# A change to a kernel

A Trainium2 kernel in Tile. Each change is traced through the code before it is run; then its result is given, and at the end why.

## The kernel

This version passes the check below. Parts that the changes do not touch are left out, as marked.

~~~python
from contextlib import ExitStack
import concourse.bass as bass
import concourse.tile as tile
from concourse import mybir
from concourse.masks import make_identity, make_upper_triangular
from concourse._compat import with_exitstack
FP = mybir.dt.float32
I32 = mybir.dt.int32
BF = mybir.dt.bfloat16
AF = mybir.ActivationFunctionType
ALU = mybir.AluOpType
AX = mybir.AxisListType
@with_exitstack
def kernel_body(
    ctx: ExitStack,
    tc: tile.TileContext,
    x: bass.AP,
    w_qkva: bass.AP,
    gamma: bass.AP,
    router_w: bass.AP,
    w0: bass.AP,
    w1: bass.AP,
    wo: bass.AP,
    out: bass.AP,
):
    nc = tc.nc
    P = 128
    B, N, D = x.shape
    NE, _, H = w0.shape
    KC = D // P
    G, S = B, N
    CAP = (int(2.0 * S / NE) + 3) // 4 * 4
    NH = CAP // P
    U = 512
    UT = U // P
    UPG = S // U
    TPG = S // P
    NC_H = -(-H // P)
    HS = [min(P, H - c * P) for c in range(NC_H)]
    HF = H // P
    EPS = 1e-5
    GB = 2
    NB = G // GB
    T = GB * TPG
    UB = GB * UPG
    NS = -(-NC_H // 2)
    SW = [min(2 * P, H - s * 2 * P) for s in range(NS)]
    const = ctx.enter_context(tc.tile_pool(name="const", bufs=1))
    wpool = ctx.enter_context(tc.tile_pool(name="weights", bufs=8))
    pa = ctx.enter_context(tc.tile_pool(name="tokens", bufs=1))
    pg = ctx.enter_context(tc.tile_pool(name="gate", bufs=1))
    route = ctx.enter_context(tc.tile_pool(name="route", bufs=2))
    pb = ctx.enter_context(tc.tile_pool(name="experts", bufs=2))
    dram = ctx.enter_context(tc.tile_pool(name="dram", bufs=1, space=bass.MemoryType.DRAM))
    psum = ctx.enter_context(tc.tile_pool(name="psum", bufs=1, space=bass.MemoryType.PSUM))
    def bank(tag, name):
        return psum.tile([P, 512], FP, tag=tag, name=name, bufs=1)
    def ps_a(name):
        return bank("aside", name)
    turn = [0]
    def ps_first(name):
        turn[0] += 1
        return bank(("z", "y0", "pa", "y1", "pb", "y2", "y3")[turn[0] % 7], name)
    gam = const.tile([P, KC], FP, tag="gam", name="gam")
    nc.scalar.dma_start(gam, gamma.rearrange("(c p) -> p c", p=P))
    wr = const.tile([P, KC, NE], FP, tag="wr", name="wr")
    nc.scalar.dma_start(wr, router_w.rearrange("(c p) e -> p c e", p=P))
    wq_sb = [pb.tile([P, 3, D], FP, tag="xc", name=f"wq_{i}", bufs=2) for i in range(2)]
    def load_x(u):
        b, hf = divmod(u, UPG)
        t = pa.tile([P, UT, D], FP, tag="xt", name=f"xt{u}", bufs=4)
        nc.sync.dma_start(t, x[b, hf * U : (hf + 1) * U, :].rearrange("(i p) d -> p i d", p=P))
        return t
    def load_w(b, e, s):
        lo, w = s * 2 * P, SW[s]
        a = wpool.tile([P, 2, KC, 2 * P], FP, tag="w01", name=f"w01_{b}_{e}_{s}", bufs=7)
        nc.sync.dma_start(a[:, 0, :, :w], w0[e, :, lo : lo + w].rearrange("(k p) h -> p k h", p=P))
        nc.sync.dma_start(a[:, 1, :, :w], w1[e, :, lo : lo + w].rearrange("(k p) h -> p k h", p=P))
        return a
    def load_wo(b, e, s):
        lo, w = s * 2 * P, SW[s]
        o = wpool.tile([P, 2, D], FP, tag="wo", name=f"wo_{b}_{e}_{s}")
        if w == 2 * P:
            nc.sync.dma_start(o, wo[e, lo : lo + w, :].rearrange("(c p) d -> p c d", p=P))
        else:
            nc.sync.dma_start(o[:w, 0, :], wo[e, lo : lo + w, :])
        return o
# ... lines 88 to 95 left out
    ident = const.tile([P, P], FP, tag="ident", name="ident")
    make_identity(nc, ident)
    before = const.tile([P, P], FP, tag="before", name="before")
    make_upper_triangular(nc, before, val=1.0, diag=False)
    ones = const.tile([P, P], FP, tag="ones", name="ones")
    nc.gpsimd.memset(ones, 1.0)
    slots = const.tile([P, CAP], BF, tag="slots", name="slots")
    nc.gpsimd.iota(slots, pattern=[[1, CAP]], base=0, channel_multiplier=0,
                   allow_small_or_imprecise_dtypes=True)
    desc = const.tile([P, NE], FP, tag="desc", name="desc")
    nc.gpsimd.iota(desc, pattern=[[-1, NE]], base=NE, channel_multiplier=0,
                   allow_small_or_imprecise_dtypes=True)
    rows = const.tile([P, 2, TPG], FP, tag="rows", name="rows")
# ... lines 109 to 112 left out
    power = const.tile([P, 2, UT], FP, tag="power", name="power")
    nc.gpsimd.memset(power, -0.5)
    wT = const.tile([P, KC, 3 * D], FP, tag="wT", name="wT")
    for k in range(KC):
        for half in range(2):
            pw = ps_first(f"pw_{k}_{half}")
            for c in range(3):
                nc.tensor.transpose(
                    pw[:, c * P : (c + 1) * P],
                    wq_sb[half][:, c, k * P : (k + 1) * P],
                    ident,
                )
            nc.scalar.activation(
                wT[:, k, half * 3 * P : (half + 1) * 3 * P], pw[:, : 3 * P],
                AF.Copy, scale=gam[:, k : k + 1],
            )
    xn_d = [dram.tile([S, D], FP, tag=f"xn{g}", name=f"xn{g}") for g in range(G)]
    y_d = [dram.tile([NE * CAP, D], FP, tag=f"y{g}", name=f"y{g}") for g in range(G)]
    x1_d = [dram.tile([U, D], FP, tag=f"x1{u}", name=f"x1{u}") for u in range(G * UPG)]
    logits, gates, yrow, tok = {}, {}, {}, {}
    def moments(t, src, nm, half):
        if half == 0:
            t["st"] = pa.tile([P, UT, 6], FP, tag="bst", name=f"bst_{nm}", bufs=2)
            t["mv"] = pa.tile([P, UT, 2], FP, tag="bmv", name=f"bmv_{nm}", bufs=3)
        for i in range(half * UT // 2, (half + 1) * UT // 2):
            nc.vector.bn_stats(t["st"][:, i, :], src[:, i, :])
            nc.vector.bn_aggr(t["mv"][:, i, :], t["st"][:, i, :])
        if half == 1:
            k = 2 if nm[0] == "a" else 1
            r = t["r"] = pa.tile([P, k, UT], FP, tag=f"r{k}", name=f"r_{nm}", bufs=3)
            nc.gpsimd.tensor_scalar(r[:, 0, :], t["mv"][:, :, 1], EPS, None, ALU.add)
            if k == 2:
                nc.gpsimd.tensor_scalar(r[:, 1, :], t["mv"][:, :, 1], 1e-37, None, ALU.max)
            nc.gpsimd.tensor_tensor(r, r, power[:, :k, :], ALU.pow)
    def scale_rows(dst, src, mv, rs):
        for i in range(UT):
            nc.vector.tensor_scalar(
                dst[:, i, :], src[:, i, :], mv[:, i, 0:1], rs[:, i : i + 1],
                ALU.subtract, ALU.mult,
            )
    def to_channels(dst, src, k, nm, ps):
        pt = ps(f"pt_{nm}_{k}")
        for i in range(UT):
            nc.tensor.transpose(
                pt[:, i * P : (i + 1) * P], src[:, i, k * P : (k + 1) * P], ident
            )
        nc.scalar.copy(dst[:, k, :], pt)
    mid_front = []
    alone = [True]
    carry, last_choice = {}, {}
    def unit_steps(u, ps):
        b, hf = divmod(u, UPG)
        t = {}
        def first_moments(half):
            if half == 0:
                for later in (u, u + 1):
                    if later < G * UPG and later not in xts:
                        xts[later] = load_x(later)
            moments(t, xts[u], f"a{u}", half)
        def first_norm():
            r, mv = t["r"], t["mv"]
            sc = pa.tile([P, UT], FP, tag="sc", name=f"sc_{u}", bufs=2)
            nc.vector.scalar_tensor_tensor(
                sc, r[:, 0, :], 1e12 * float(D) ** 0.5, r[:, 1, :], ALU.mult, ALU.min
            )
            t["h"] = pa.tile([P, UT, D], FP, tag="h", name=f"h_{u}")
# ... lines 179 to 181 left out
            off = pa.tile([P, UT], FP, tag="off", name=f"off_{u}", bufs=2)
# ... lines 183 to 188 left out
        def h_channels(k):
            if k == 0:
                t["hT"] = pa.tile([P, KC, U], FP, tag="hT", name=f"hT_{u}", bufs=2)
            to_channels(t["hT"], t["h"], k, f"h{u}", ps)
        def project(c, nm):
            pp = ps(f"p{nm}_{u}_{c}")
            for k in range(KC):
                nc.tensor.matmul(
                    pp, lhsT=wT[:, k, c * P : (c + 1) * P], rhs=t["hT"][:, k, :],
                    start=(k == 0), stop=(k == KC - 1),
                )
            return pp
        def gate_a(c):
            ap = project(2 * KC + c, "a")
            at = pa.tile([P, U], FP, tag="at", name=f"at_{u}_{c}", bufs=2)
            nc.scalar.activation(at, ap, AF.Tanh, scale=0.5)
            i = nc.gpsimd.tensor_scalar(at, at, 0.5, 0.5, ALU.mult, ALU.add)
            if u == UB - 1:
                mid_front.append(i)
            t["at", c] = at
        def scan(c):
            kvp = project(KC + c, "kv")
            y = pa.tile([P, U], FP, tag=f"y{c}", name=f"y_{u}_{c}", bufs=2)
            first = 0.0 if hf == 0 else carry[c][:, U - 1 : U]
            nc.vector.tensor_tensor_scan(y, t["at", c], kvp, first, ALU.mult, ALU.add)
            carry[c] = y
        def mix(c):
            if c == 0:
                t["oT"] = pa.tile([P, KC, U], FP, tag="oT", name=f"oT_{u}")
            qp = project(c, "q")
            nc.vector.tensor_tensor(t["oT"][:, c, :], qp, carry[c], ALU.mult)
        def to_tokens(j):
            po = ps(f"po_{u}_{j}")
            for i in range(2):
                for c in range(KC):
                    nc.tensor.transpose(
                        po[:, i * D + c * P : i * D + (c + 1) * P],
                        t["oT"][:, c, (2 * j + i) * P : (2 * j + i + 1) * P],
                        ident,
                    )
            xs = xts[u][:, 2 * j : 2 * j + 2, :].rearrange("p i d -> p (i d)")
            nc.vector.tensor_tensor(xs, po, xs, ALU.add)
        def second_moments(half):
            if half == 0:
                nc.sync.dma_start(x1_d[u].rearrange("(i p) d -> p i d", p=P), xts[u])
            moments(t, xts[u], f"f{u}", half)
        def second_norm():
            xn = pa.tile([P, UT, D], FP, tag="xn", name=f"xn_{u}", bufs=1)
            scale_rows(xn, xts.pop(u), t["mv"], t["r"][:, 0, :])
            nc.sync.dma_start(
                xn_d[b][hf * U : (hf + 1) * U, :].rearrange("(i p) d -> p i d", p=P), xn
            )
            t["xn"] = xn
        def x_channels(k):
            if k == 0:
                t["xnT"] = pa.tile([P, KC, U], FP, tag="xnT", name=f"xnT_{u}")
            to_channels(t["xnT"], t["xn"], k, f"x{u}", ps)
        def router():
            blk, ub = divmod(u, UB)
            if ub == 0:
                logits[blk] = route.tile([P, T, NE], FP, tag="logits", name=f"logits{blk}", bufs=1)
# ... lines 250 to 261 left out
        def each(f):
            return [lambda c=c: f(c) for c in range(KC)]
# ... lines 264 to 268 left out
    def gate_steps(n):
        V = nc.vector
        tt = V.tensor_tensor
        v = {}
        def over_e(a):
            return a.unsqueeze(2).to_broadcast([P, T, NE])
        def ten(tag, shape):
            v[tag] = pg.tile(shape, FP, tag=tag, name=f"{tag}_{n}")
            return v[tag]
        def softmax():
            gates[n] = route.tile([P, 2, T], FP, tag="gates", name=f"gates{n}", bufs=3)
            yrow[n] = route.tile([P, 2, T], I32, tag="yrow", name=f"yrow{n}", bufs=3)
            tok[n] = route.tile([P, GB, NH, NE], I32, tag="tok", name=f"tok{n}", bufs=2)
            L = logits[n]
            raw = ten("raw", [P, T, NE])
            red = ten("red", [P, T])
            V.tensor_reduce(red, L, AX.X, ALU.max)
            tt(raw, L, over_e(red), ALU.subtract)
            nc.scalar.activation(raw, raw, AF.Exp)
        def softmax_sum():
            raw, red = v["raw"], v["red"]
            V.tensor_reduce(red, raw, AX.X, ALU.add)
            V.reciprocal(red, red)
            tt(raw, raw, over_e(red), ALU.mult)
# ... lines 293 to 308 left out
        def counts():
            m = v["m"]
            mg = m.rearrange("p r (g j) e -> p r g j e", g=GB)
            mc = ten("mc", [P, 2, GB, TPG + 1, NE])
            V.memset(mc[:, :, :, 0, :], 0.0)
            for j in range(TPG):
                tt(mc[:, :, :, j + 1, :], mc[:, :, :, j, :], mg[:, :, :, j, :], ALU.add)
            v["mc"] = mc
# ... lines 317 to 331 left out
        def places():
# ... lines 333 to 350 left out
            if n == NB - 1:
# ... lines 352 to 357 left out
                last_pos = route.tile([P, T], FP, tag="last_pos", name="last_pos", bufs=1)
                last_gate = route.tile([P, T], FP, tag="last_gate", name="last_gate", bufs=1)
# ... lines 360 to 367 left out
            tn = pg.tile([P, 2, T, 2, NE], BF, tag="tn", name=f"tn_{n}")
# ... lines 369 to 380 left out
        def one_hot(gl, part):
            pos = v["pos"]
            for q in range(part * 8, part * 8 + 8):
                r, j = divmod(q, TPG)
                t = gl * TPG + j
                at = pg.tile([P, CAP], BF, tag="oneh", name=f"oneh_{n}_{gl}_{q}", bufs=16)
                V.tensor_scalar(at, slots, pos[:, r, t : t + 1], None, ALU.is_equal)
                hot[gl, q] = at
        def tokens(gl):
# ... lines 390 to 402 left out
            td = pg.tile([P, NH, NE], FP, tag="td", name=f"td_{n}_{gl}")
# ... lines 404 to 410 left out
    def combine_steps(n):
        xs, rows_of, spare = {}, {}, []
        def spare_rows():
            r = []
            for pool, tag, k in ((pb, "xc", 2), (pa, "h", 1), (pa, "oT", 1), (pb, "yT", 1)):
                for i in range(k):
                    t = pool.tile([P, UT, D], FP, tag=tag, name=f"far_{tag}_{i}", bufs=k)
                    r += [t[:, q, :] for q in range(UT)]
            for tag in ("y0", "y1"):
                for i in range(2):
                    t = pa.tile([P, 2, D], FP, tag=tag, name=f"far_{tag}_{i}", bufs=2)
                    r += [t[:, q, :] for q in range(2)]
            return r + [
                pb.tile([P, D], FP, tag="yg", name=f"far_yg_{i}", bufs=4) for i in range(4)
            ]
        def fetch(u, i):
            b, hf = divmod(u, UPG)
            if i == 0:
                if n == NB - 1:
                    xs[u] = pa.tile([P, UT, D], FP, tag="xt", name=f"xc{u}", bufs=4)
                    late_rows[u] = xs[u]
                    if u == n * UB:
                        spare.extend(spare_rows())
                else:
                    xs[u] = pb.tile([P, UT, D], FP, tag="xc", name=f"xc{u}", bufs=2)
                nc.sync.dma_start(xs[u], x1_d[u].rearrange("(i p) d -> p i d", p=P))
            t = (u - n * UB) * UT + i
            n_rows = (NE - (n == NB - 1)) * CAP
            rows_of[u, i] = []
            for r in range(2):
                if n == NB - 1:
                    yg = spare.pop(0)
                else:
                    yg = pb.tile([P, D], FP, tag="yg", name=f"yg_{u}_{i}_{r}", bufs=4)
                nc.gpsimd.indirect_dma_start(
                    out=yg, out_offset=None, in_=y_d[b][:n_rows, :],
                    in_offset=bass.IndirectOffsetOnAxis(ap=yrow[n][:, r, t : t + 1], axis=0),
                )
                rows_of[u, i].append(yg)
        def add(u, i, vector=True):
            b, hf = divmod(u, UPG)
            t = (u - n * UB) * UT + i
            for r, yg in enumerate(rows_of.pop((u, i))):
                gate, row = gates[n][:, r, t : t + 1], xs[u][:, i, :]
                if vector:
                    nc.vector.scalar_tensor_tensor(row, yg, gate, row, ALU.mult, ALU.add)
                else:
                    nc.gpsimd.tensor_scalar(yg, yg, gate, None, ALU.mult)
                    nc.gpsimd.tensor_tensor(row, row, yg, ALU.add)
            if i == UT - 1 and n < NB - 1:
                nc.sync.dma_start(
                    out[b, hf * U : (hf + 1) * U, :].rearrange("(i p) d -> p i d", p=P),
                    xs.pop(u),
                )
        return [(lambda u=u, i=i: fetch(u, i), lambda u=u, i=i, **k: add(u, i, **k))
                for u in range(n * UB, (n + 1) * UB) for i in range(UT)]
    late_rows, places_of = {}, {}
    def last_expert_steps():
        lo = (NB - 1) * UB
        def by_token(u, j):
            at = pa.tile([P, 2, CAP], FP, tag="at", name=f"sent_{u}_{j}", bufs=2)
            for i in range(2):
                t = (u - lo) * UT + 2 * j + i
                nc.vector.tensor_scalar(
                    at[:, i, :], slots, last_choice["pos"][:, t : t + 1], last_choice["gate"][:, t : t + 1],
                    ALU.is_equal, ALU.mult,
                )
            places_of[u, j] = at
        def by_slot(u, j):
            if j == 0:
                places_of[u] = pa.tile(
                    [P, NH, U], FP, tag=("hT", "hT", "xn", "xnT")[u - lo], name=f"places_{u}",
                    bufs=(2, 2, 1, 1)[u - lo]
                )
            pt = ps_a(f"pt_s{u}_{j}")
            for i in range(2):
                for hh in range(NH):
                    nc.tensor.transpose(
                        pt[:, (hh * 2 + i) * P : (hh * 2 + i + 1) * P],
                        places_of[u, j][:, i, hh * P : (hh + 1) * P], ident,
                    )
            nc.scalar.copy(
                places_of[u][:, :, 2 * j * P : (2 * j + 2) * P],
                pt.rearrange("p (h s) -> p h s", h=NH),
            )
        return [f for u in range(lo, lo + UB) for j in range(2)
                for f in (lambda u=u, j=j: by_token(u, j), lambda u=u, j=j: by_slot(u, j))]
    def add_last_expert(u, ot):
        b, hf = divmod(u, UPG)
        for j in range(2):
            pc = bank(("z", "pa", "pb", "aside")[(2 * u + j) % 4], f"pc_{u}_{j}")
            for i in range(2):
                for hh in range(NH):
# ... lines 504 to 508 left out
            xs = late_rows[u][:, 2 * j : 2 * j + 2, :].rearrange("p i d -> p (i d)")
            nc.vector.tensor_tensor(xs, pc, xs, ALU.add)
            r0 = hf * U + j * 2 * P
            nc.sync.dma_start(
                out[b, r0 : r0 + 2 * P, :].rearrange("(i p) d -> p i d", p=P),
                late_rows[u][:, 2 * j : 2 * j + 2, :],
            )
    units = [(n, e) for n in range(NB) for e in range(NE)]
    sets = [(n, e, s) for n, e in units for s in range(NS)]
    w01, wos, sums, inputs, cols, tbs = {}, {}, {}, {}, {}, {}
    def gather_unit(n, e):
        xs = []
        for q in range(GB * NH):
            gl, hh = divmod(q, NH)
            xg = pb.tile([P, D], FP, tag="xg", name=f"xg_{n}_{e}_{q}", bufs=4)
            nc.gpsimd.indirect_dma_start(
                out=xg, out_offset=None, in_=xn_d[n * GB + gl][:, :],
                in_offset=bass.IndirectOffsetOnAxis(ap=tok[n][:, gl, hh, e : e + 1], axis=0),
            )
            xs.append(xg)
        inputs[n, e] = xs
    def input_channels(n, e, k):
        if k == 0:
            cols[n, e] = pb.tile([P, KC, GB, CAP], FP, tag="xT", name=f"xT_{n}_{e}")
        pt = ps_a(f"px_{n}_{e}_{k}")
        for q in range(UT):
            nc.tensor.transpose(
                pt[:, q * P : (q + 1) * P], inputs[n, e][q][:, k * P : (k + 1) * P], ident
            )
        nc.vector.tensor_copy(cols[n, e][:, k, :, :].rearrange("p g s -> p (g s)"), pt)
    def column_sums(n, e, half):
        xT = cols[n, e]
        b11, b12, b21, b22 = xT[:, 0, 0], xT[:, 0, 1], xT[:, 1, 0], xT[:, 1, 1]
        if half == 0:
            tbs[n, e] = pb.tile([P, 4, CAP], FP, tag="tb", name=f"tb_{n}_{e}")
        tb = tbs[n, e]
        t1, t2, t3, t4 = (tb[:, i, :] for i in range(4))
        V = nc.vector
        if half == 0:
            V.tensor_tensor(t1, b12, b11, ALU.subtract)
            V.tensor_tensor(t2, b22, t1, ALU.subtract)
            return
        V.tensor_tensor(t3, b22, b12, ALU.subtract)
        V.tensor_tensor(t4, b21, t2, ALU.subtract)
        cols[n, e] = b11, b21, b22, t1, t2, t3, t4
    def row_sums(j):
        n, e, s = sets[j]
        w = SW[s]
        (a11, a12), (a21, a22) = [[w01[j][:, r, k, :w] for k in range(KC)] for r in range(2)]
        sb = pb.tile([P, 4, 2 * P], FP, tag="sb", name=f"sb_{n}_{e}_{s}")
        s1, s2, s3, s4 = (sb[:, i, :w] for i in range(4))
        eng = nc.vector if j >= len(sets) - NS + 2 else nc.gpsimd
        eng.tensor_tensor(s1, a21, a22, ALU.add)
        eng.tensor_tensor(s2, s1, a11, ALU.subtract)
        eng.tensor_tensor(s3, a11, a21, ALU.subtract)
        eng.tensor_tensor(s4, a12, s2, ALU.subtract)
        sums[j] = a11, a12, a22, s1, s2, s3, s4
    osums, osums_of = {}, set()
    def plain(n, e):
        return n == NB - 1 and e >= NE - 2
    def out_sums(j):
        n, e, s = sets[j]
        if s == NS - 1 or plain(n, e):
            return
        a11, a12, a21, a22 = [
            wos[j][:, k, i * P : (i + 1) * P] for i in range(2) for k in range(2)
        ]
        so = pb.tile([P, 4, P], FP, tag="so", name=f"so_{n}_{e}_{s}", bufs=2)
        s1, s2, s3, s4 = (so[:, i, :] for i in range(4))
        eng = nc.gpsimd
        eng.tensor_tensor(s1, a21, a22, ALU.add)
        eng.tensor_tensor(s2, s1, a11, ALU.subtract)
        eng.tensor_tensor(s3, a11, a21, ALU.subtract)
        eng.tensor_tensor(s4, a12, s2, ALU.subtract)
        osums[j] = a11, a12, a22, s1, s2, s3, s4
        osums_of.add(j)
    class Set:
        def __init__(self, j):
            self.j = j
            self.n, self.e, self.s = sets[j]
            self.nq = min(2, NC_H - 2 * self.s)
            self.hs = HS[2 * self.s]
            self.wide = slice(0, self.nq * CAP)
            self.a = sums.pop(j)
            self.b = cols[self.n, self.e]
        def mm(self, ps, a, b, first):
            hs = self.hs
            for i in range(self.nq):
                nc.tensor.matmul(
                    ps[:hs, i * CAP : (i + 1) * CAP], lhsT=a[:, i * hs : (i + 1) * hs], rhs=b,
                    start=first and i == 0, stop=True, skip_group_check=True,
                )
        def ten(self, tag, nm, bufs):
            t = pb.tile([P, 2 * CAP], FP, tag=tag, name=f"{nm}_{self.n}_{self.e}_{self.s}", bufs=bufs)
            return t[: self.hs, self.wide]
        def cut(self, ps):
            return ps[: self.hs, self.wide]
    ys = {}
    def keep_output(n, e, gl, ps):
        ot = pb.tile([P, NH, D], FP, tag="ot", name=f"ot_{n}_{e}_{gl}")
        nc.scalar.copy(ot.rearrange("p h d -> p (h d)"), ps)
        if (n, e) == units[-1]:
            ys[gl] = ot
            return
        nc.sync.dma_start(
            y_d[n * GB + gl][e * CAP : (e + 1) * CAP, :].rearrange("(h p) d -> p h d", p=P), ot
        )
    def outputs(st, part):
        gl, hh = divmod(part, 2)
        n, e, s, hs = st.n, st.e, st.s, st.hs
        if part % 2 == 0 and s == 0:
            ys[n, e, gl] = bank(f"y{gl}", f"py_{n}_{e}_{gl}")
        po = ys[n, e, gl]
        for i in range(st.nq):
            nc.tensor.matmul(
                po[:, hh * D : (hh + 1) * D],
                lhsT=st.hid[:hs, gl, i, hh * P : (hh + 1) * P], rhs=wos[st.j][:hs, i, :],
                start=(s == 0 and hh == 0 and i == 0), stop=True, skip_group_check=True,
            )
        if part % 2 == 1 and s == NS - 1:
            keep_output(n, e, gl, ys.pop((n, e, gl)))
    ACC = {"p1": (0, 0), "p6": (0, 1), "p2": (1, 0), "p3": (1, 1), "p7": (2, 0), "p5": (2, 1),
           "p4": (3, 0), "x": (3, 1)}
    def add_product(st, name, lhsT, rhs):
        n, e = st.n, st.e
        i, half = ACC[name]
        fresh = (n, e, i) not in ys
        if fresh:
            ys[n, e, i] = bank(f"y{i}", f"acc_{n}_{e}_{i}")
        nc.tensor.matmul(
            ys[n, e, i][:, half * CAP : (half + 1) * CAP], lhsT=lhsT, rhs=rhs,
            start=fresh, stop=True, skip_group_check=True,
        )
    def hid_sums(st):
        b11, b12, b21, b22 = [st.hid[:, g, k, :] for k in range(2) for g in range(2)]
        tw = pb.tile([P, 4, CAP], FP, tag="tw", name=f"tw_{st.n}_{st.e}_{st.s}", bufs=1)
        t1, t2, t3, t4 = (tw[:, i, :] for i in range(4))
        V = nc.vector
        V.tensor_tensor(t1, b12, b11, ALU.subtract)
        V.tensor_tensor(t2, b22, t1, ALU.subtract)
        V.tensor_tensor(t3, b22, b12, ALU.subtract)
        V.tensor_tensor(t4, b21, t2, ALU.subtract)
        st.t = t1, t2, t3, t4
    def out_work(st):
        if st is None:
            return [], [], []
        parts = [lambda q=q: outputs(st, q) for q in range(4)]
        if plain(st.n, st.e):
            return parts[:2], [], parts[2:]
        if st.s == NS - 1:
            def one(name, g, i):
                hs = st.hs
                add_product(st, name, wos[st.j][:hs, 0, i * P : (i + 1) * P], st.hid[:hs, g, 0, :])
            return (
                [lambda: one("p2", 0, 0), lambda: one("p3", 0, 1)],
                [lambda: one("p4", 1, 0), lambda: one("x", 1, 1)], [],
            )
        a11, a12, a22, s1, s2, s3, s4 = osums.pop(st.j)
        b11, b21, b22 = st.hid[:, 0, 0, :], st.hid[:, 0, 1, :], st.hid[:, 1, 1, :]
        def prod(name):
            t1, t2, t3, t4 = st.t if name in ("p5", "p6", "p7", "p3") else [None] * 4
            add_product(st, name, *{
                "p1": (a11, b11), "p2": (a12, b21), "p6": (s2, t2), "p5": (s1, t1),
                "p7": (s3, t3), "p4": (s4, b22), "p3": (a22, t4),
            }[name])
        f = {k: (lambda k=k: prod(k)) for k in ACC if k != "x"}
        early = [f["p1"], f["p2"]]
        late = [f["p6"], f["p7"], f["p5"], f["p3"], f["p4"]]
        if st.s == 0:
            return [], [], early + late
        return early, [], late
    yts = {}
    def join_outputs(st):
        n, e = st.n, st.e
        V = nc.vector
        acc = {k: ys[n, e, i] for k, (i, half) in ACC.items()}
        halves = [acc[k].rearrange("p (h s) -> p h s", h=2) for k in ("p1", "p2", "p7", "p4")]
        u = pb.tile([P, 3, CAP], FP, tag="u", name=f"u_{n}_{e}", bufs=1)
        yt = pb.tile([P, 2, GB, CAP], FP, tag="yT", name=f"yT_{n}_{e}", bufs=1)
        nc.scalar.copy(u[:, 0, :], halves[0][:, 0, :])
        V.tensor_tensor(u[:, 1, :], u[:, 0, :], halves[0][:, 1, :], ALU.add)
        V.tensor_tensor(u[:, 2, :], u[:, 1, :], halves[2][:, 0, :], ALU.add)
        V.tensor_tensor(yt[:, :, 0, :], u[:, 0::2, :], halves[1], ALU.add)
        V.tensor_tensor(
            yt[:, :, 1, :], u[:, 1:3, :],
            halves[2][:, 1:2, :].to_broadcast([P, 2, CAP]), ALU.add,
        )
        V.tensor_tensor(yt[:, :, 1, :], yt[:, :, 1, :], halves[3], ALU.add)
        for i in range(4):
            ys.pop((n, e, i))
        yts[n, e] = yt
    def output_rows(n, e, gl):
        pt = ps_a(f"pt_y{n}_{e}_{gl}")
        for hh in range(NH):
            for i in range(2):
                nc.tensor.transpose(
                    pt[:, hh * D + i * P : hh * D + (i + 1) * P],
                    yts[n, e][:, i, gl, hh * P : (hh + 1) * P], ident,
                )
        keep_output(n, e, gl, pt)
    def first_sum(st):
        st.c12 = st.ten("cg", "c12", 3)
        nc.vector.tensor_tensor(st.c12, st.snap1, st.cut(st.pb), ALU.add)
    def first_gate(st):
        nc.scalar.activation(st.c12, st.c12, AF.Gelu_apprx_tanh)
    def second_gate(st):
        h22 = st.h2[: st.hs, 1, st.wide]
        nc.vector.tensor_tensor(h22, h22, st.c12, ALU.mult)
    def run_set(j, last, pump, between):
        V, A = nc.vector, nc.scalar
        st = Set(j)
        a11, a12, a22, s1, s2, s3, s4 = st.a
        b11, b21, b22, t1, t2, t3, t4 = st.b
        nm = f"{st.n}_{st.e}_{st.s}"
        z, p_a, p_b = bank("z", f"z_{nm}"), bank("pa", f"pa_{nm}"), bank("pb", f"pb_{nm}")
        st.pb = p_b
        st.hid = pb.tile([P, GB, 2, CAP], FP, tag="hid", name=f"hid_{nm}", bufs=3)
        st.h2 = st.hid.rearrange("p g c s -> p g (c s)")
        zz = st.cut(z)
        early, middle, late = out_work(last)
        st.mm(z, a11, b11, True)
        snap0 = st.ten("snap", "sn0", 4)
        A.copy(snap0, zz)
        if last:
            first_gate(last)
        st.mm(p_a, a12, b21, True)
        c11 = st.ten("cg", "c11", 3)
        V.tensor_tensor(c11, snap0, st.cut(p_a), ALU.add)
        if last:
            second_gate(last)
        for f in early:
            f()
        st.mm(z, s2, t2, False)
        st.snap1 = st.ten("snap", "sn1", 4)
        A.copy(st.snap1, zz)
        A.activation(c11, c11, AF.Gelu_apprx_tanh)
        if last and last.j in osums_of:
            hid_sums(last)
        st.mm(p_b, s1, t1, True)
        between()
        st.mm(z, s3, t3, False)
        snap2 = st.ten("snap", "sn2", 4)
        A.copy(snap2, zz)
        V.tensor_tensor(st.h2[: st.hs, 1, st.wide], snap2, st.cut(p_b), ALU.add)
        for f in middle:
            f()
        pump()
        for f in late[:-4]:
            f()
        st.mm(z, a22, t4, False)
        V.tensor_tensor(st.h2[: st.hs, 0, st.wide], zz, c11, ALU.mult)
        for f in late[-4:]:
            f()
        st.mm(p_b, s4, b22, False)
        first_sum(st)
        if last and last.s == NS - 1 and not plain(last.n, last.e):
            join_outputs(last)
        pump()
        return st
    def blend(*lists):
        order = [((i + 0.5) / len(a), k, f) for k, a in enumerate(lists) for i, f in enumerate(a)]
        return [f for _, _, f in sorted(order, key=lambda x: x[:2])]
    def token_steps(banks):
        parts = {u: unit_steps(u, banks) for u in range(G * UPG)}
        lists, steps, gate = [], list(parts[0][0]), []
        for u in range(G * UPG + 1):
            now = []
            if u < G * UPG:
                now.append(parts[u][1])
            if u > 0 and u != UB:
                now.append(parts[u - 1][2])
            if u + 1 < G * UPG:
                now.append(parts[u + 1][0])
            if u == UB:
                lists.append(steps + parts[u - 1][2] + gate_steps(0))
                steps = []
            if gate:
                now.append(gate)
            steps += blend(*now)
            if gate or u == UB + 1:
                lists.append(steps)
                steps, gate = [], []
            if u > UB and u % UB == 0:
                gate = gate_steps(u // UB - 1)
        lists.append(steps + gate)
        return lists
    AHEAD = 6
    def load_set(j):
        if j < len(sets):
            w01[j] = load_w(*sets[j])
    def load_out(j):
        if j < len(sets):
            wos[j] = load_wo(*sets[j])
    token_work = token_steps(lambda name: ps_first(name) if alone[0] else ps_a(name))
    with tc.manual_schedule(engines={mybir.EngineType.SP}):
        for j in range(AHEAD):
            load_set(j)
            load_out(j)
        for f in token_work[0]:
            f()
        gather_unit(0, 0)
        for k in range(KC):
            input_channels(0, 0, k)
        for half in range(2):
            column_sums(0, 0, half)
        with tc.issue_after(mid_front[0].ins):
            row_sums(0)
        for f in token_work[1]:
            f()
    alone[0] = False
    PUMPS = 2 * NE * NS
    with tc.manual_schedule():
        last, late = None, [[] for _ in range(UB)]
        for n in range(NB):
            plan = {}
            if n + 1 < NB:
                steps = token_work[n + 2]
                for i, f in enumerate(steps):
                    plan.setdefault(i * (PUMPS - 8) // len(steps), []).append(f)
                plan.setdefault(PUMPS - 7, []).append(lambda n=n: gather_unit(n + 1, 0))
            if n > 0:
                for i, (fetch, add) in enumerate(combine_steps(n - 1)):
                    plan.setdefault(9 + 5 * i, []).append(fetch)
                    plan.setdefault(min(11 + 5 * i, PUMPS - 1), []).append(add)
            if n == NB - 1:
                for i, f in enumerate(last_expert_steps()):
                    plan.setdefault(8 + 2 * i, []).append(f)
                for i, (fetch, add) in enumerate(combine_steps(n)):
                    k = PUMPS - 2 * NS + 2 + i * 10 // 16
                    plan.setdefault(k, []).append(fetch)
                    if k + 5 < PUMPS - 2:
                        plan.setdefault(k + 5, []).append(add)
                    else:
                        late[i // UT].append(add)
            at = [0]
            def pump():
                for f in plan.pop(at[0], []):
                    f()
                j, half = at[0] // 2 + n * NE * NS, at[0] % 2
                e, s = at[0] // (2 * NS), j % NS
                nxt = (n, e + 1) if e + 1 < NE else (n + 1, 0)
                if nxt in units:
                    if half == 0 and s == 0 and e + 1 < NE:
                        gather_unit(*nxt)
                    if s == (4, 5)[1 - half]:
                        column_sums(*nxt, 1 - half)
                at[0] += 1
            def between():
                q = at[0] // 2
                e, s = q // NS, q % NS
                nxt = (n, e + 1) if e + 1 < NE else (n + 1, 0)
                if s in (3, 4) and nxt in units:
                    input_channels(*nxt, s - 3)
                before = (n, e - 1) if e > 0 else (n - 1, NE - 1)
                if s in (1, 2) and before in yts:
                    output_rows(*before, s - 1)
                    if s == 2:
                        yts.pop(before)
            for j in range(n * NE * NS, (n + 1) * NE * NS):
                if j + 1 < len(sets):
                    row_sums(j + 1)
                out_sums(j)
                st = run_set(j, last, pump, between)
                load_set(j + AHEAD)
                load_out(j + AHEAD)
                last = st
        first_gate(last)
        second_gate(last)
        for part in range(4):
            outputs(last, part)
        for i, u in enumerate(range((NB - 1) * UB, NB * UB)):
            for q, f in enumerate(late[i]):
                f(vector=q % 2 == 0)
            add_last_expert(u, ys[u // UPG - (NB - 1) * GB])
_INS = ['L0_attn_x', 'L0_attn_w_qkva', 'L0_attn_gamma', 'L0_ffn_router_w',
        'L0_ffn_w0_kernel', 'L0_ffn_w1_kernel', 'L0_ffn_wo_kernel']
_OUTS = [((8, 1024, 256), 'float32')]
def kernel(**inputs):
# ... lines 887 to 893 left out
    for name in _INS:
        a = _np.ascontiguousarray(inputs[name])
        arrays[f"in_{name}_dram"] = a
        args.append(nc.dram_tensor(f"in_{name}_dram", a.shape, _mybir.dt.from_np(a.dtype), kind="ExternalInput").ap())
    for i, (shape, dtype) in enumerate(_OUTS):
        dt = _mybir.dt.from_np(_np.dtype(dtype))
        args.append(nc.dram_tensor(f"out_{i}_dram", shape, dt, kind="ExternalOutput").ap())
    with _tile.TileContext(nc) as tc:
        kernel_body(tc, *args)
    r = _run(nc, [arrays], core_ids=[0])
    got = tuple(r.results[0][f"out_{i}_dram"] for i in range(len(_OUTS)))
    return got[0]
~~~

## The check

Each version is built for the chip and then run in the instruction-level simulator with its race detector on. The run must end, and the outputs must be finite and agree with the reference within bounds. A version can fail by a data race, a semaphore race, a deadlock, NaN or inf, wrong values, a read of memory that it has not written, or a refusal by the build. The simulator fills memory that was never written with NaN and refuses most reads of bytes that still belong to an earlier tile. Tile gives a tile its slot at its first write; tiles of one tag take their slots in the order in which the code first writes them, while other ready work may be reordered; a deadlock over slots is found when the kernel is built. The race detector takes semaphore waits and drains, with what follows from them, as order. Queue order serves between TensorE's matmuls and transposes, except in the row-tile case below; on another engine it does not order a compute instruction's write after an earlier compute instruction's read, whatever the distance. It also counts as data races, when nothing orders them, two engines on one PSUM bank and 32-partition quadrant, reads included; two matmuls from different row tiles of one tiling mode into one bank and quadrant; and two Pool instructions in which different Q7 cores both read or both write the same 16 partitions, the cores being counted from each operand's start partition. A wait on an engine's compute instruction covers its earlier compute instructions. Most reads of SBUF or PSUM bytes last written under another tensor's name are refused, padding included.

## Change 1, to the kernel above

~~~diff
--- before.py
+++ after.py
@@ -46,7 +46,7 @@
     NS = -(-NC_H // 2)
     SW = [min(2 * P, H - s * 2 * P) for s in range(NS)]
     const = ctx.enter_context(tc.tile_pool(name="const", bufs=1))
-    wpool = ctx.enter_context(tc.tile_pool(name="weights", bufs=8))
+    wpool = ctx.enter_context(tc.tile_pool(name="weights", bufs=7))
     pa = ctx.enter_context(tc.tile_pool(name="tokens", bufs=1))
     pg = ctx.enter_context(tc.tile_pool(name="gate", bufs=1))
     route = ctx.enter_context(tc.tile_pool(name="route", bufs=2))
@@ -73,7 +73,7 @@
         return t
     def load_w(b, e, s):
         lo, w = s * 2 * P, SW[s]
-        a = wpool.tile([P, 2, KC, 2 * P], FP, tag="w01", name=f"w01_{b}_{e}_{s}", bufs=7)
+        a = wpool.tile([P, 2, KC, 2 * P], FP, tag="w01", name=f"w01_{b}_{e}_{s}", bufs=6)
         nc.sync.dma_start(a[:, 0, :, :w], w0[e, :, lo : lo + w].rearrange("(k p) h -> p k h", p=P))
         nc.sync.dma_start(a[:, 1, :, :w], w1[e, :, lo : lo + w].rearrange("(k p) h -> p k h", p=P))
         return a
@@ -535,20 +535,19 @@
             nc.tensor.transpose(
                 pt[:, q * P : (q + 1) * P], inputs[n, e][q][:, k * P : (k + 1) * P], ident
             )
-        nc.vector.tensor_copy(cols[n, e][:, k, :, :].rearrange("p g s -> p (g s)"), pt)
+        nc.scalar.copy(cols[n, e][:, k, :, :].rearrange("p g s -> p (g s)"), pt)
     def column_sums(n, e, half):
         xT = cols[n, e]
         b11, b12, b21, b22 = xT[:, 0, 0], xT[:, 0, 1], xT[:, 1, 0], xT[:, 1, 1]
         if half == 0:
             tbs[n, e] = pb.tile([P, 4, CAP], FP, tag="tb", name=f"tb_{n}_{e}")
         tb = tbs[n, e]
-        t1, t2, t3, t4 = (tb[:, i, :] for i in range(4))
+        t1, t3, t2, t4 = (tb[:, i, :] for i in range(4))
         V = nc.vector
         if half == 0:
-            V.tensor_tensor(t1, b12, b11, ALU.subtract)
-            V.tensor_tensor(t2, b22, t1, ALU.subtract)
+            V.tensor_tensor(tb[:, :2, :], xT[:, :, 1], xT[:, 0], ALU.subtract)
             return
-        V.tensor_tensor(t3, b22, b12, ALU.subtract)
+        V.tensor_tensor(t2, b22, t1, ALU.subtract)
         V.tensor_tensor(t4, b21, t2, ALU.subtract)
         cols[n, e] = b11, b21, b22, t1, t2, t3, t4
     def row_sums(j):
@@ -563,7 +562,7 @@
         eng.tensor_tensor(s3, a11, a21, ALU.subtract)
         eng.tensor_tensor(s4, a12, s2, ALU.subtract)
         sums[j] = a11, a12, a22, s1, s2, s3, s4
-    osums, osums_of = {}, set()
+    osums = {}
     def plain(n, e):
         return n == NB - 1 and e >= NE - 2
     def out_sums(j):
@@ -581,7 +580,6 @@
         eng.tensor_tensor(s3, a11, a21, ALU.subtract)
         eng.tensor_tensor(s4, a12, s2, ALU.subtract)
         osums[j] = a11, a12, a22, s1, s2, s3, s4
-        osums_of.add(j)
     class Set:
         def __init__(self, j):
             self.j = j
@@ -639,55 +637,46 @@
             ys[n, e, i][:, half * CAP : (half + 1) * CAP], lhsT=lhsT, rhs=rhs,
             start=fresh, stop=True, skip_group_check=True,
         )
-    def hid_sums(st):
+    def hid_sums(st, half):
         b11, b12, b21, b22 = [st.hid[:, g, k, :] for k in range(2) for g in range(2)]
-        tw = pb.tile([P, 4, CAP], FP, tag="tw", name=f"tw_{st.n}_{st.e}_{st.s}", bufs=1)
-        t1, t2, t3, t4 = (tw[:, i, :] for i in range(4))
         V = nc.vector
-        V.tensor_tensor(t1, b12, b11, ALU.subtract)
+        if half == 0:
+            st.tw = pb.tile([P, 4, CAP], FP, tag="tw", name=f"tw_{st.n}_{st.e}_{st.s}", bufs=2)
+            V.tensor_tensor(st.tw[:, :2, :], st.hid[:, 1], st.hid[:, :, 0], ALU.subtract)
+            return
+        t1, t3, t2, t4 = (st.tw[:, i, :] for i in range(4))
         V.tensor_tensor(t2, b22, t1, ALU.subtract)
-        V.tensor_tensor(t3, b22, b12, ALU.subtract)
         V.tensor_tensor(t4, b21, t2, ALU.subtract)
         st.t = t1, t2, t3, t4
     def out_work(st):
-        if st is None:
-            return [], [], []
-        parts = [lambda q=q: outputs(st, q) for q in range(4)]
         if plain(st.n, st.e):
-            return parts[:2], [], parts[2:]
+            return [lambda q=q: outputs(st, q) for q in range(4)]
         if st.s == NS - 1:
             def one(name, g, i):
                 hs = st.hs
                 add_product(st, name, wos[st.j][:hs, 0, i * P : (i + 1) * P], st.hid[:hs, g, 0, :])
-            return (
-                [lambda: one("p2", 0, 0), lambda: one("p3", 0, 1)],
-                [lambda: one("p4", 1, 0), lambda: one("x", 1, 1)], [],
-            )
+            return [lambda: one("p2", 0, 0), lambda: one("p3", 0, 1),
+                    lambda: one("p4", 1, 0), lambda: one("x", 1, 1)]
         a11, a12, a22, s1, s2, s3, s4 = osums.pop(st.j)
         b11, b21, b22 = st.hid[:, 0, 0, :], st.hid[:, 0, 1, :], st.hid[:, 1, 1, :]
-        def prod(name):
-            t1, t2, t3, t4 = st.t if name in ("p5", "p6", "p7", "p3") else [None] * 4
-            add_product(st, name, *{
-                "p1": (a11, b11), "p2": (a12, b21), "p6": (s2, t2), "p5": (s1, t1),
-                "p7": (s3, t3), "p4": (s4, b22), "p3": (a22, t4),
-            }[name])
-        f = {k: (lambda k=k: prod(k)) for k in ACC if k != "x"}
-        early = [f["p1"], f["p2"]]
-        late = [f["p6"], f["p7"], f["p5"], f["p3"], f["p4"]]
-        if st.s == 0:
-            return [], [], early + late
-        return early, [], late
+        t1, t2, t3, t4 = st.t
+        return [lambda p=p: add_product(st, *p) for p in (
+            ("p1", a11, b11), ("p2", a12, b21), ("p4", s4, b22), ("p7", s3, t3),
+            ("p6", s2, t2), ("p5", s1, t1), ("p3", a22, t4),
+        )]
     yts = {}
-    def join_outputs(st):
-        n, e = st.n, st.e
+    def join_outputs(n, e, part):
         V = nc.vector
         acc = {k: ys[n, e, i] for k, (i, half) in ACC.items()}
         halves = [acc[k].rearrange("p (h s) -> p h s", h=2) for k in ("p1", "p2", "p7", "p4")]
-        u = pb.tile([P, 3, CAP], FP, tag="u", name=f"u_{n}_{e}", bufs=1)
+        if part == 0:
+            u = yts["u"] = pb.tile([P, 3, CAP], FP, tag="u", name=f"u_{n}_{e}", bufs=1)
+            nc.scalar.copy(u[:, 0, :], halves[0][:, 0, :])
+            V.tensor_tensor(u[:, 1, :], u[:, 0, :], halves[0][:, 1, :], ALU.add)
+            V.tensor_tensor(u[:, 2, :], u[:, 1, :], halves[2][:, 0, :], ALU.add)
+            return
+        u = yts.pop("u")
         yt = pb.tile([P, 2, GB, CAP], FP, tag="yT", name=f"yT_{n}_{e}", bufs=1)
-        nc.scalar.copy(u[:, 0, :], halves[0][:, 0, :])
-        V.tensor_tensor(u[:, 1, :], u[:, 0, :], halves[0][:, 1, :], ALU.add)
-        V.tensor_tensor(u[:, 2, :], u[:, 1, :], halves[2][:, 0, :], ALU.add)
         V.tensor_tensor(yt[:, :, 0, :], u[:, 0::2, :], halves[1], ALU.add)
         V.tensor_tensor(
             yt[:, :, 1, :], u[:, 1:3, :],
@@ -714,7 +703,7 @@
     def second_gate(st):
         h22 = st.h2[: st.hs, 1, st.wide]
         nc.vector.tensor_tensor(h22, h22, st.c12, ALU.mult)
-    def run_set(j, last, pump, between):
+    def run_set(j, last, due, pump, between):
         V, A = nc.vector, nc.scalar
         st = Set(j)
         a11, a12, a22, s1, s2, s3, s4 = st.a
@@ -725,44 +714,54 @@
         st.hid = pb.tile([P, GB, 2, CAP], FP, tag="hid", name=f"hid_{nm}", bufs=3)
         st.h2 = st.hid.rearrange("p g c s -> p g (c s)")
         zz = st.cut(z)
-        early, middle, late = out_work(last)
+        work = [f for o in due for f in out_work(o)]
+        summed = last and last.s < NS - 1 and not plain(last.n, last.e)
+        joined = units[units.index((st.n, st.e)) - 1] if st.s == 1 and j > NS else None
+        if joined and plain(*joined):
+            joined = None
+        def products(share):
+            for _ in range(min(len(work), share)):
+                work.pop(0)()
+        more = 2 * (len(due) > 1)
         st.mm(z, a11, b11, True)
         snap0 = st.ten("snap", "sn0", 4)
         A.copy(snap0, zz)
         if last:
             first_gate(last)
+        products(2 + more)
         st.mm(p_a, a12, b21, True)
         c11 = st.ten("cg", "c11", 3)
         V.tensor_tensor(c11, snap0, st.cut(p_a), ALU.add)
         if last:
             second_gate(last)
-        for f in early:
-            f()
+        if joined:
+            products(2)
         st.mm(z, s2, t2, False)
         st.snap1 = st.ten("snap", "sn1", 4)
         A.copy(st.snap1, zz)
         A.activation(c11, c11, AF.Gelu_apprx_tanh)
-        if last and last.j in osums_of:
-            hid_sums(last)
+        products(1 + more)
+        if joined:
+            join_outputs(*joined, 0)
         st.mm(p_b, s1, t1, True)
-        between()
+        pump()
         st.mm(z, s3, t3, False)
         snap2 = st.ten("snap", "sn2", 4)
         A.copy(snap2, zz)
         V.tensor_tensor(st.h2[: st.hs, 1, st.wide], snap2, st.cut(p_b), ALU.add)
-        for f in middle:
-            f()
-        pump()
-        for f in late[:-4]:
-            f()
+        if summed:
+            hid_sums(last, 0)
+        products(2)
+        between()
         st.mm(z, a22, t4, False)
         V.tensor_tensor(st.h2[: st.hs, 0, st.wide], zz, c11, ALU.mult)
-        for f in late[-4:]:
-            f()
+        products(8)
         st.mm(p_b, s4, b22, False)
         first_sum(st)
-        if last and last.s == NS - 1 and not plain(last.n, last.e):
-            join_outputs(last)
+        if summed:
+            hid_sums(last, 1)
+        if joined:
+            join_outputs(*joined, 1)
         pump()
         return st
     def blend(*lists):
@@ -792,7 +791,7 @@
                 gate = gate_steps(u // UB - 1)
         lists.append(steps + gate)
         return lists
-    AHEAD = 6
+    AHEAD = 5
     def load_set(j):
         if j < len(sets):
             w01[j] = load_w(*sets[j])
@@ -816,9 +815,13 @@
         for f in token_work[1]:
             f()
     alone[0] = False
+    def due_in(st):
+        if plain(st.n, st.e):
+            return max(st.j + 1, len(sets) - 2 * NS + 2)
+        return st.j + 2
     PUMPS = 2 * NE * NS
     with tc.manual_schedule():
-        last, late = None, [[] for _ in range(UB)]
+        last, pending, late = None, [], [[] for _ in range(UB)]
         for n in range(NB):
             plan = {}
             if n + 1 < NB:
@@ -828,8 +831,8 @@
                 plan.setdefault(PUMPS - 7, []).append(lambda n=n: gather_unit(n + 1, 0))
             if n > 0:
                 for i, (fetch, add) in enumerate(combine_steps(n - 1)):
-                    plan.setdefault(9 + 5 * i, []).append(fetch)
-                    plan.setdefault(min(11 + 5 * i, PUMPS - 1), []).append(add)
+                    plan.setdefault(13 + 5 * i, []).append(fetch)
+                    plan.setdefault(min(15 + 5 * i, PUMPS - 1), []).append(add)
             if n == NB - 1:
                 for i, f in enumerate(last_expert_steps()):
                     plan.setdefault(8 + 2 * i, []).append(f)
@@ -860,22 +863,26 @@
                 if s in (3, 4) and nxt in units:
                     input_channels(*nxt, s - 3)
                 before = (n, e - 1) if e > 0 else (n - 1, NE - 1)
-                if s in (1, 2) and before in yts:
-                    output_rows(*before, s - 1)
-                    if s == 2:
+                if s in (2, 5) and before in yts:
+                    output_rows(*before, s // 5)
+                    if s == 5:
                         yts.pop(before)
             for j in range(n * NE * NS, (n + 1) * NE * NS):
                 if j + 1 < len(sets):
                     row_sums(j + 1)
-                out_sums(j)
-                st = run_set(j, last, pump, between)
+                if j > 0:
+                    out_sums(j - 1)
+                due = [o for o in pending if due_in(o) <= j]
+                pending = pending[len(due):]
+                last = run_set(j, last, due, pump, between)
+                pending.append(last)
                 load_set(j + AHEAD)
                 load_out(j + AHEAD)
-                last = st
         first_gate(last)
         second_gate(last)
-        for part in range(4):
-            outputs(last, part)
+        for o in pending:
+            for part in range(4):
+                outputs(o, part)
         for i, u in enumerate(range((NB - 1) * UB, NB * UB)):
             for q, f in enumerate(late[i]):
                 f(vector=q % 2 == 0)
~~~

### Trace

1. The hunks, in order.
- `wpool` goes from 8 to 7 bufs, which sizes tag `wo`.
- `w01` goes from 7 to 6 bufs.
- The PSUM copy in `input_channels` moves to ScalarE. `column_sums` merges t1 and t3.
- `osums_of` is dropped (two hunks).
- `hid_sums` is split in halves and `tw` goes from 1 to 2 bufs. `out_work` returns one list. `join_outputs` is split in two parts (`u`, `yT`, banks y0 to y3).
- `run_set` takes `due`. `pump` and `between` swap places. The join moves to s=1.
- `AHEAD` goes from 6 to 5.
- `due_in` and `pending` are added.
- Combine `fetch` and `add` move four pumps later (tags `xc`, `yg`).
- `output_rows` moves to s=2 and s=5. `out_sums` runs one set later. The tail runs over `pending`.

2. Constants. D=256 gives KC=2. The 512-wide copy into `(g s)` gives CAP=256, so NE=8 and NH=2. NB=4, UB=4, UT=4. The code tests `s == 5`, and the last fetch at `PUMPS - 2 * NS + 2 + 9` must lie below PUMPS, so NS≥6; the trace takes NS=6, PUMPS=96. A block has 48 sets; j below is local to the block.

3. Merged sums. `xT[:, :, 1]` is (b12, b22) and `xT[:, 0]` is (b11, b12), so slots 0 and 1 hold b12−b11 and b22−b12, matching `t1, t3, t2, t4`. `st.hid[:, 1]` is (b12, b22) and `st.hid[:, :, 0]` is (b11, b12), with the same result. All inputs are SBUF from partition 0. ScalarE may read PSUM, and the output is fp32.

4. Swapped `pump` and `between`. `between` now sees `at[0]` = 2q+1, and `// 2` still gives q. `input_channels` runs at s=3 and s=4, ahead of the second pump of s=4, where `column_sums(.., 0)` reads both k. `gather_unit(n + 1, 0)` at pump 89 is in s=2, before s=3.

5. Are the product inputs ready? A set j that is not plain is due at j+2. `out_sums(j)` is called before run j+1. Both `hid_sums` halves run in j+1 after `second_gate(last)`, so `st.t` exists. Slots:
- `so` (2): j−1 is written while j−2 is read.
- `tw` (2): the same pattern.
- `hid` (3): j, j−1 and j−2 are live.
- After run j, `w01` holds j+1 to j+5 in six slots.
- `wo` holds j−1 to j+5, seven of seven. The slot taken belonged to j−2, last read in run j.
SBUF changes by −4 −2 +4 KiB, a net fall.

6. Accumulation banks. At s=2 the order p1, p2, p4, p7 opens y0, y1, y3, y2 with `start=fresh`. The Trainium skill, "PSUM — Partial Sum Buffer", states that the first flag clears the written bits of the whole bank, so p6, p5, p3 and later `x` overwrite on first touch. At s=1 the four `one` products of the previous unit are issued by `products(2 + more)` and `if joined: products(2)`. Part 0 reads p1, p6 and p7, finished at s=0. Part 1 pops the banks before s=2 reopens them. `j > NS` excludes j=1 and admits j=7.

7. Plain experts of the last block. Sets 36 to 41 are due at 38, 38, 39, 40, 41, 42, and set 35 at 37. The order is monotone, so `pending[len(due):]` drops the right entries.
- At j=38 the first four products belong to set 36; those of set 37 follow `second_gate`.
- At j=39, `products(2)` precedes `second_gate(last)`. Does it read ungated data? Parts 0 and 1 have gl=0, and the gate writes `h2[:, 1]`, so it does not.
- Expert 6 is stored in run 42 (pumps 84 and 85), before the first fetch at 86.
- The tail finds only set 47.

8. `y_d` for block n−1. The last `output_rows` is in `between` of s=5, after pump 10, and the first fetch is at pump 13. `yT` (1 slot) is read at s=5 and rewritten at the next s=1. For expert 5 of the last block that read comes before `far_yT` is written.

9. Overlap of the two combines at n=3. Before the change the last fetch of block 2 was at 9+75=84 and its add at 86. That add was entered in `plan` ahead of the block-3 fetch at k=86. Now they sit at 88 and 90.
- `xc11` (tag `xc`, `bufs=2`) is written at pump 73. It is released only by the store `xs.pop(u)` in the add at pump 90.
- `spare_rows` begins with `(pb, "xc", 2)`: rows 0 to 3 are `far_xc_0` and rows 4 to 7 are `far_xc_1`. Each fetch pops two rows.
- k = 86 + i·10//16 gives 86, 86, 87, 87, 88 for i = 0 to 4.
- Pump 86: `far_xc_0` takes the slot of `xc10`, released at pump 70.
- Pump 87: i=2 first writes `far_xc_1` by `nc.gpsimd.indirect_dma_start`. Both slots are held.

10. Can either slot come free before that write?
- `xc11` needs the VectorE add at pump 90. That add reads `yg_11_3_*`, written by the GpSimd gathers of pump 88, which the code places after the blocked gather of pump 87 on the same queue.
- `far_xc_0` needs its adds at k+5=91. They are on VectorE behind the add of pump 90.
The Trainium skill, "PSUM — Partial Sum Buffer", states that the VectorE and GpSimd queues are strict FIFO. This region is inside `with tc.manual_schedule():`. With the code's order kept, the cycle is: the gather at 87 waits for the store at 90, which waits for the add at 90, which waits for the gather at 88, which waits for the gather at 87.

11. The escape. The cycle breaks only if the pump-88 gathers are moved ahead of the pump-87 gather. Their `yg` slots are free, because `far_yg` (rows 28 to 31) is first written at pumps 94 and 95. Whether `manual_schedule` allows that move is left open here. In the order as written, a third live `xc` tile is asked of two slots from pump 87 to pump 90.

12. Remaining places. For n=1 and n=2 there are no spare rows. `xc` and `yg` alternate fetch and add two pumps apart, ending at 90, below 96. The bodies of `router`, `tokens` and `add_last_expert` are partly left out and untouched by the diff.

13. Weighing. Arithmetic, flags and the resized tags close in steps 3 to 8. The one open fault is the `xc` shortage in step 9, caused by `13 + 5 * i` and `15 + 5 * i`. It is certain if the manual order is kept, and a deadlock over slots is found at build, before any simulated fault. A pass would need the scheduler to reorder the GpSimd gathers. The version is expected to fail by deadlock.

Verdict before the run: it deadlocks (chance of passing: 20 in 100).

### Result

The version deadlocked.

~~~text
DeadlockException: Deadlock detected!
Tile far_xc_1_15898 (needed by I-15939, InstDMACopy from kernel.py::445) is waiting for a slot of tag 'xc' of pool 'experts' (bufs=2); all of that tag's slots are held by far_xc_0_15897, xc11_15477.
If the tiles on a line above must be live at the same time, raise bufs= for their tag or give some of them another tag.
  line 908, in kernel: with _tile.TileContext(nc) as tc:
~~~

## Trying a fix

Steps 9 and 10 found it: far_xc_1 asks for tag xc (bufs=2) at pump 87 while far_xc_0 and xc11 hold both slots until pumps 91 and 90. A repair must finish block 2's adds before pump 86, yet keep the first fetch at 13.

~~~diff
--- before.py
+++ after.py
@@ -832,6 +832,6 @@
             if n > 0:
                 for i, (fetch, add) in enumerate(combine_steps(n - 1)):
-                    plan.setdefault(13 + 5 * i, []).append(fetch)
-                    plan.setdefault(min(15 + 5 * i, PUMPS - 1), []).append(add)
+                    plan.setdefault(13 + 14 * i // 3, []).append(fetch)
+                    plan.setdefault(min(15 + 14 * i // 3, PUMPS - 1), []).append(add)
             if n == NB - 1:
                 for i, f in enumerate(last_expert_steps()):
~~~

The last fetch falls at 13 + 70 = 83 and its add and store at 85, so xc11 is released before the first far tile at 86. Fetches stay four or five pumps apart and each add two later, so yg never holds more than two live tiles. No space is added. The remaining risk is a race or wrong value in the reworked products or join, which the build deadlock would have hidden. Chance of passing: 83 in 100.

The patched version passed the check.

The run confirms that the shortage is gone; the patched version was not run on a chip. The patch cures the fault, giving up the five-pump spacing and part of the late delay. "must finish block 2's adds before pump 86" is too strict: the kernel ends them at 86. By step 8, a first fetch at 11 would follow the last `output_rows` too. "yg never holds more than two live tiles" fails at the end: four `far_yg` are live.

## Why change 1 failed

A tile takes its slot at its first write, and tiles of one tag are first written in code order. When all slots of the tag are held, the work that frees at least one of them therefore must not itself wait, by data or by the order kept on an engine, for that write; here the store that frees `xc11` depended on gathers queued behind the blocked one, and the adds that free `far_xc_0` stood behind that store's add on VectorE. Before the change `min(11 + 5 * i, PUMPS - 1)` protected these lines, since block 2's last add came ahead of the second spare tile.

On a chip. The build stops while the instructions are being ordered, so no program exists and nothing reaches a chip.

The trace in hindsight. Step 9 decided it, and step 10 supplied the cycle. The doubt of step 11 is settled: the build did not move the pump-88 gathers ahead. Its "only if" is false, and so is step 13's claim that a pass would need the gathers reordered: the pump-91 adds need only the gathers of pump 86, so moving them ahead of the pump-90 add on VectorE would have freed `far_xc_0`. The build did not do that either.

Step 9's release of `xc10` at pump 70 recounts as 15+5·11 and holds. Step 2 rested on inference, as H is not printed; the message fits NS=6. Step 10 assumed that `manual_schedule` keeps the written order, and the result agrees. The trace named no second fault, and the patched version met none in the check.

To carry over. When a change delays the steps that release a tile, or brings forward a write that borrows its tag, recount the position of the last release against the first write of every later tile that borrows the same tag. Where the live count in code order exceeds `bufs`, check that some release does not itself wait for the blocked write, by data or by queue order.
